# A change to a kernel

A Trainium2 kernel in raw Bass. Each change is traced through the code before it is run; then its result is given, and at the end why.

## The inputs

The reference program's inputs, by name, type and shape:

~~~text
x: float32 [32, 64, 256]
ctx_1024: float32 [32, 64, 128]
L0_xattn_Wq: float32 [256, 256]
L0_xattn_bq: float32 [256]
L0_xattn_Wk: float32 [128, 256]
L0_xattn_bk: float32 [256]
L0_xattn_Wv: float32 [128, 256]
L0_xattn_bv: float32 [256]
L0_xattn_Wkv_dca: float32 [128, 512]
L0_xattn_bkv_dca: float32 [512]
L0_xattn_qn_w: float32 [16]
L0_xattn_qn_b: float32 [16]
L0_xattn_kn_w: float32 [16]
L0_xattn_kn_b: float32 [16]
L0_xattn_kn_dca_w: float32 [16]
L0_xattn_kn_dca_b: float32 [16]
L0_xattn_Wo: float32 [256, 256]
L0_xattn_bo: float32 [256]
L0_ffn_gate_weight: float32 [32, 256]
L0_ffn_gate_up_proj: float32 [32, 192, 256]
L0_ffn_down_proj: float32 [32, 256, 96]
L0_ffn_layer_alpha: float32 []
~~~

## The kernel

This version passes the check below. Parts that the changes do not touch are left out, as marked.

~~~python
import numpy as np
import concourse.bass as bass
from concourse import mybir
from concourse.bass import ds
F32 = mybir.dt.float32
F32R = mybir.dt.float32r
ALU = mybir.AluOpType
ACT = mybir.ActivationFunctionType
AX = mybir.AxisListType.X
P = 128
BATCH, SEQ, D = 32, 64, 256
TOKENS = BATCH * SEQ
CTX, DCA = 128, 16
MAIN = SEQ - DCA
HEADS, HD = 16, 16
HC = HEADS // 2
RT = 4
EXPERTS, INTER, TOP_K = 32, 96, 8
TAU = 0.05
LN_EPS, HEAD_EPS = 1e-5, 1e-6
GROUP = 512
GROUPS = TOKENS // GROUP
PAIRS = GROUP // P
KC = D // P
CHUNKS = EXPERTS * INTER // P
SLOTS = 3
CREDIT = 3
LAG = 2
ROUTER_AT = 5
AHEAD_SPLIT = 4
W_Q, B_Q, PART_K = 0, 512, 768
W_KM, W_KD, B_K, PART_V = 768, 1024, 1280, 1536
W_VM, W_VD, B_V, W_O, B_O, W_G, W_END = 1536, 1792, 2048, 2304, 2816, 3072, 3136
C_ID, C_ODD, C_ALL, C_KIND, C_END = 0, 128, 130, 258, 386
PAR_QW, PAR_QB, PAR_K, PAR_ALPHA, PAR_END = 0, 1, 2, 6, 7
def build(nc, x, yT, w_attn, consts, params, w_up, w_down, out, c_dram):
    place = [nc.sbuf_base + (-nc.sbuf_base) % 64]
    top = nc.sbuf_usable_end
    def at(cursor, name, shape, dt=F32):
        size = int(np.prod(shape[1:])) * 4
        t = nc.alloc_sbuf_tensor_at(name, shape, dt, offset=cursor[0])
        cursor[0] += size + (-size) % 32
        assert cursor[0] <= top, (name, cursor[0], top)
        return t
# ... lines 45 to 63 left out
    a1 = [place[0]]
    w_hi = at(a1, "w_hi", [P, W_O], F32R)
    w_lo = at(a1, "w_lo", [P, W_O], F32R)
    ones_kind = at(a1, "ones_kind", [P, P], F32R)
    y_raw = at(a1, "y_raw", [P, TOKENS])
# ... lines 69 to 97 left out
    ln = at(both, "ln", [P, 2, PAIRS])
    rl = at(both, "rl", [P, 2, PAIRS])
    nw = at(both, "nw", [P, 3, PAIRS * HEADS])
    rt = at(both, "rt", [P, 5, PAIRS, EXPERTS])
    r8 = at(both, "r8", [P, 5, PAIRS, TOP_K])
    r1 = at(both, "r1", [P, 5, PAIRS])
    combined = at(both, "combined", [P, GROUPS * PAIRS, EXPERTS])
    experts_major = kn[0:EXPERTS, 0:GROUP // D, :].rearrange("p a d -> p (a d)")
    F2 = nc.alloc_psum_tensor("F2", [P, 2, 512], F32)
    M2 = nc.alloc_psum_tensor("M2", [P, 2, 512], F32)
    S4 = nc.alloc_psum_tensor("S4", [P, 4, 512], F32)
    CT = S4[0:EXPERTS, 3, :]
    LATE = S4[:, 2:4, :]
    LAST = GROUPS - 1
    PER = dict(
        x_in=16, var1=1, seed1=1, xn=4, xT=2, x_hi=2, x_lo=2, y_hi=2, y_lo=2, q=2, k=2,
        q_sq=2, k_sq=2, ssq=4, seed2=2, qn=2, kn=2, qT=2, kT=2, qT_sb=2, k_diag=2, v=4, v_diag=4,
        s=4, s_sub=4, s_exp=4, s_rcp=4, prob=4, pT=8, pT_sb=8, ctx=4, c_hi=2, c_lo=2, o=2, res=2, var2=1,
        seed3=1, xn2=4, x2T=2, x2_hi=2, x2_lo=2, logitT=1, logitT_sb=1, logit=1, l_sub=1, l_exp=1, kept=1, comb=1, keep=32,
        dve=0,
    )
    sems = {n: nc.alloc_semaphore(f"s_{n}") for n in PER}
    s_cT, s_c_sb, s_c_out = (nc.alloc_semaphore(n) for n in ("s_cT", "s_c_sb", "s_c_out"))
    s_const, s_y_raw, s_wq, s_w, s_centred, s_w_hi, s_w_lo, s_ones, s_zero_y, s_raw, s_ln, s_hold, s_late_ln, s_late_dve = (
        nc.alloc_semaphore(n) for n in
        ("s_const", "s_y_raw", "s_wq", "s_w", "s_centred", "s_w_hi", "s_w_lo", "s_ones", "s_zero_y", "s_raw", "s_ln",
         "s_hold", "s_late_ln", "s_late_dve"))
    DVE_LINKS = 27
    LN_PER = 4
    AHEAD = dict(v=1, s=1, s_sub=1, ctx=1, res=1, l_sub=1, qT=1, v_diag=1 + 1, prob=1, o=1 + 2, keep=1)
    def per_group(engine, g):
        def wait(name, n):
            assert n > 0 or n + AHEAD[name] > 0
            engine.wait_ge(sems[name], g * PER[name] + n + AHEAD.get(name, 0))
        return wait
    def splits(hi, lo):
        return ((hi, 0), (hi, 1), (lo, 0))
    def pipeline(engine, steps, *chains, setup={}, late=(), between={}):
        for g in (-2, -1):
            for step, lead in steps:
                if g + lead >= 0:
                    step(g + lead)
                    if g == -2 and step in setup:
                        setup[step]()
        before = [c.n for c in chains]
        with engine.Fori(0, GROUPS - 2) as g:
            for c in chains:
                c.base = g * c.per_round
            for step, lead in steps:
                step(g + lead)
            for c, n in zip(chains, before):
                assert c.n - n == c.per_round, (c.n - n)
        for c, n in zip(chains, before):
            c.base, c.n = 0, n + (GROUPS - 2) * c.per_round
        for g in (GROUPS - 2, GROUPS - 1):
            for step, lead in steps:
                if g + lead < GROUPS and not (g == LAST and step in late):
                    step(g + lead)
                for further, group in between.get((g, step), ()):
                    further(group)
    class Chain:
        def __init__(self, engine, sem, per_round):
            self.engine, self.sem, self.per_round, self.n, self.base = engine, sem, per_round, 0, 0
        def mark(self, ins):
            self.n += 1
            ins.then_inc(self.sem, 1)
            return self.n
        def need(self, n):
            self.engine.wait_ge(self.sem, self.base + n)
        def link(self, ins):
            self.need(self.mark(ins))
    def keep_x2(engine, g):
        per_group(engine, g)("x2_lo", 2)
        for keep, part in ((x2_hi, f_hi), (x2_lo, f_lo)):
            engine.dma_start(keep[:].bitcast(F32)[:, :, ds(g * GROUP, GROUP)], part[:].bitcast(F32))\
                .then_inc(sems["keep"], 16)
    def tensor_steps(pe, o_banks, x2_banks):
        T = nc.tensor
        def split_product(dst, left, right, first, last):
            T.matmul(dst, left[0], right[0], start=first, stop=False)
            T.matmul(dst, left[0], right[1], start=False, stop=False)
            return T.matmul(dst, left[1], right[0], start=False, stop=last)
        def project(dst_banks, bias, w_col, name):
            hi, lo = (wo_hi, wo_lo) if name == "o" else (w_hi, w_lo)
            for j in range(2):
                if name == "o":
# ... lines 184 to 192 left out
        def transposes(wait, name_in, per, src, dst, name_out, free=None):
            for c in range(KC):
                if free:
                    free(c)
                for p in range(PAIRS):
                    if c == 0 and p % per == 0:
                        wait(name_in, p // per + 1)
                    ins = T.transpose(dst[:, c, p * P:(p + 1) * P], src[:, p, c * P:(c + 1) * P], ident)
                ins.then_inc(sems[name_out], 1)
        wait_o = [None]
        def project_o(g):
            wait_o[0] = per_group(pe, g)
            wait_o[0]("s_sub", 4)
            project(o_banks, B_O - W_O, 0, "o")
        def x2_transposes(g):
            transposes(per_group(pe, g), "xn2", 1, kn, x2_banks, "x2T")
        def logits(g):
            wait = per_group(pe, g)
            wait("x2_lo", 2)
            for c in range(KC):
                w = slice(W_G - W_O + c * EXPERTS, W_G - W_O + (c + 1) * EXPERTS)
                ins = split_product(x2_banks[0:EXPERTS, 0, :], (wo_hi[:, w], wo_lo[:, w]),
                                    (f_hi[:, c, :], f_lo[:, c, :]), c == 0, c == KC - 1)
            ins.then_inc(sems["logitT"], 1)
        def logit_transposes(g):
            per_group(pe, g)("logitT_sb", 1)
            pe.sem_inc(s_hold, 1)
            for p in range(PAIRS):
                ins = T.transpose(x2_banks[:, 1, p * EXPERTS:(p + 1) * EXPERTS], experts_major[:, p * P:(p + 1) * P],
                                  ident[0:EXPERTS, 0:EXPERTS])
            ins.then_inc(sems["logit"], 1)
        def combined_transposes(g):
            pe.wait_ge(sems["comb"], g + 1)
            if g:
                pe.wait_ge(s_c_sb, g)
            for p in range(PAIRS):
                ins = T.transpose(CT[:, p * P:(p + 1) * P], combined[:, g * PAIRS + p, :], ident)
            ins.then_inc(s_cT, 1)
        return (split_product, project, transposes), (project_o, x2_transposes, logits, logit_transposes, combined_transposes)
    def scalar_steps(act, lns, x2_banks):
        A = nc.scalar
        def seed(src, tmp, dst, scale, eps_col, name):
            lns.link(A.activation(tmp, src, ACT.Ln, scale=scale, bias=eps[:, eps_col:eps_col + 1]))
            A.activation(dst, tmp, ACT.Exp, scale=-0.5).then_inc(sems[name], 1)
        def seed3(g):
            wait = per_group(act, g)
            wait("var2", 1)
            seed(mv[:, 1, :, 1], ln[:, 1, :], rl[:, 1, :], 1.0, 0, "seed3")
        def x2_high(g):
            wait = per_group(act, g)
            for c in range(KC):
                wait("x2T", c + 1)
                A.activation(f_hi[:, c, :], x2_banks[:, c, :], ACT.Copy).then_inc(sems["x2_hi"], 1)
        def copy_logits(g):
            per_group(act, g)("logitT", 1)
            A.activation(experts_major, x2_banks[0:EXPERTS, 0, :], ACT.Copy).then_inc(sems["logitT_sb"], 1)
        def logit_exp(g):
            wait = per_group(act, g)
            wait("l_sub", 1)
            A.activation(rt[:, 0], rt[:, 0], ACT.Exp).then_inc(sems["l_exp"], 1)
        def copy_combined(g, dst):
            act.wait_ge(s_cT, g + 1)
            A.activation(dst, CT, ACT.Copy).then_inc(s_c_sb, 1)
        return seed, (seed3, x2_high, copy_logits, logit_exp), copy_combined
    def vector_steps(dve, chain, o_banks, x2_banks):
        V = nc.vector
        lk = chain.link
        def hold():
            dve.sem_inc(s_hold, 1)
        def newton(var, scale, e, y, n):
            v, t = nw[:, 1, 0:n], nw[:, 2, 0:n]
            V.tensor_scalar(v, var, scale, e, ALU.mult, ALU.add)
            lk(V.tensor_tensor(t, y, y, ALU.mult))
            lk(V.tensor_tensor(t, t, v, ALU.mult))
            lk(V.tensor_scalar(t, t, -0.5, 1.5, ALU.mult, ALU.add))
            lk(V.tensor_tensor(y, y, t, ALU.mult))
# ... lines 269 to 277 left out
        def apply_norm(dst, g, i, wait, var_name, seed_name, out_name):
# ... lines 279 to 281 left out
            for p in range(PAIRS):
                V.tensor_scalar(dst[:, p, :], x1[:, ds(g * PAIRS + p, 1), :].rearrange("p a d -> p (a d)"),
                                mv[:, i, p, 0:1], rl[:, i, p:p + 1], ALU.subtract, ALU.mult)\
                    .then_inc(sems[out_name], 1)
        def residual(g):
            wait = per_group(dve, g)
            for j in range(2):
# ... lines 289 to 293 left out
            moments(g, 1, "var2")
        def norm2(g):
            apply_norm(kn, g, 1, per_group(dve, g), "var2", "seed3", "xn2")
        def x2_low(g):
            wait = per_group(dve, g)
            for c in range(KC):
                wait("x2_hi", c + 1)
                V.tensor_tensor(f_lo[:, c, :], x2_banks[:, c, :], f_hi[:, c, :].bitcast(F32), ALU.subtract)\
                    .then_inc(sems["x2_lo"], 1)
        L = x2_banks[:, 1, 0:PAIRS * EXPERTS].rearrange("p (a e) -> p a e", e=EXPERTS)
        wide = [P, PAIRS, EXPERTS]
        def col(i):
            return r1[:, i, :].unsqueeze(2).broadcast_to(wide)
        def router_max(g):
            wait = per_group(dve, g)
            wait("logit", 1)
            lk(V.tensor_reduce(r1[:, 0, :], L, axis=AX, op=ALU.max))
            V.tensor_tensor(rt[:, 0], L, col(0), ALU.subtract).then_inc(sems["l_sub"], 1)
        marked, weight, active, fallback = rt[:, 1], rt[:, 2], rt[:, 3], rt[:, 4]
        top, top_w, scaled, is_max, candidate = (r8[:, i] for i in range(5))
        alpha = par[:, PAR_ALPHA:PAR_ALPHA + 1]
        def router_keep(g):
            per_group(dve, g)("l_exp", 1)
            V.tensor_copy(combined[:, ds(g * PAIRS, PAIRS), :], rt[:, 0]).then_inc(sems["kept"], 1)
        def of_group(g):
            return combined[:, g * PAIRS:(g + 1) * PAIRS, :]
        def router_top(g):
# ... lines 321 to 330 left out
            lk(V.reciprocal(r1[:, 1, :], r1[:, 1, :]))
            in_top = chain.mark(V.tensor_tensor(top_w, top, r1[:, 1, :].unsqueeze(2).broadcast_to([P, PAIRS, TOP_K]),
                                                ALU.mult))
            all_w = chain.mark(V.tensor_tensor(weight, e, col(1), ALU.mult))
            chain.need(in_top)
            in_top = chain.mark(V.tensor_scalar(scaled, top_w, alpha, None, ALU.mult))
            chain.need(all_w)
            V.tensor_scalar(active, weight, alpha, TAU, ALU.mult, ALU.is_ge)
            chain.need(in_top)
        def router_fallback(g):
            e = of_group(g)
            lk(V.tensor_reduce(r1[:, 2, :], scaled, axis=AX, op=ALU.max))
            in_top = chain.mark(V.tensor_tensor(is_max, scaled, r1[:, 2, :].unsqueeze(2)
                                                .broadcast_to([P, PAIRS, TOP_K]), ALU.is_equal))
            V.tensor_scalar(r1[:, 3, :], r1[:, 2, :], TAU, None, ALU.is_lt)
            chain.need(in_top)
            in_top = chain.mark(V.tensor_tensor(is_max, is_max, top, ALU.mult))
            V.scalar_tensor_tensor(active, marked, 0.0, active, ALU.is_lt, ALU.mult)
            chain.need(in_top)
            lk(V.tensor_reduce(candidate[:, :, 0:1], is_max, axis=AX, op=ALU.max))
            hold()
# ... lines 352 to 354 left out
        def router_weights(g):
# ... lines 356 to 361 left out
            V.tensor_tensor(of_group(g), active, col(4), ALU.mult).then_inc(sems["comb"], 1)
        return (newton, moments, apply_norm), (residual, norm2, x2_low, router_max, router_keep, router_top, router_fallback, router_weights)
    with nc.Block() as block:
        @block.sync
        def _(sp):
            for name, n in AHEAD.items():
                sp.sem_inc(sems[name], n)
            sp.dma_start(x1[:, 0:PAIRS, :], x[:, 0:PAIRS, :]).then_inc(sems["x_in"], 16)
            sp.dma_start(con[:], consts).then_inc(s_const, 16)
            sp.dma_start(par[:], params).then_inc(s_const, 16)
            sp.dma_start(y_raw[:], yT).then_inc(s_y_raw, 16)
            for g in range(1, GROUPS):
                sp.wait_ge(sems["x_in"], 16 * g)
                sp.dma_start(x1[:, g * PAIRS:(g + 1) * PAIRS, :], x[:, g * PAIRS:(g + 1) * PAIRS, :])\
                    .then_inc(sems["x_in"], 16)
            for i in range(4):
                n = CHUNKS // 4
                sp.dma_start(up_raw[:, i * n:(i + 1) * n], w_up[:, i * n:(i + 1) * n]).then_inc(s_raw, 16)
            with sp.Fori(0, LAST) as g:
                keep_x2(sp, g)
            sp.wait_ge(s_c_sb, 1)
            sp.dma_start(c_dram[:, 0:GROUP], c_first).then_inc(s_c_out, 16)
            sp.wait_ge(sems["keep"], 32 * LAST + AHEAD["keep"])
        kinds = ((0, MAIN), (MAIN, SEQ))
        @block.gpsimd
        def _(pool):
            G = nc.gpsimd
            G.memset(v_diag[:], 0.0)
            for t in (*y_hi, *y_lo):
                last = G.memset(t[:].bitcast(F32), 0.0)
            last.then_inc(s_zero_y, 1)
            pool.wait_ge(s_zero_y, 1)
            pool.wait_ge(s_y_raw, 16)
            def context_low(g):
                wait = per_group(pool, g)
                y = y_raw[:, ds(g * GROUP, GROUP)].rearrange("p (a b s) -> p a b s", b=2, s=SEQ)
                for i, (a, b) in enumerate(kinds):
                    wait("y_hi", i + 1)
                    for t, n in ((0, 2), (2, 1)):
                        ins = G.tensor_tensor(y_lo[i][:, :, t:t + n, a:b], y[:, :, 0:n, a:b],
                                              y_hi[i][:, :, t:t + n, a:b].bitcast(F32), ALU.subtract)
                    ins.then_inc(sems["y_lo"], 1)
            def normalise(p):
                def step(g):
                    wait = per_group(pool, g)
                    wait("s_rcp", p + 1)
                    for i, (a, b) in enumerate(kinds):
                        t = prob[p % 2][:, :, a:b]
                        ins = G.tensor_tensor(t, t, sm[:, p % 2, i, :].unsqueeze(2).broadcast_to([P, HEADS, b - a]),
                                              ALU.mult)
                    ins.then_inc(sems["prob"], 1)
                return step
            pipeline(pool, [(context_low, 1), (normalise(2), 0), (normalise(3), 0), (normalise(0), 1),
                            (normalise(1), 1)])
        @block.scalar
        def _(act):
            A = nc.scalar
            act.dma_start(w_raw[:, 0:PART_K], w_attn[:, 0:PART_K]).then_inc(s_wq, 16)
            act.dma_start(w_raw[:, PART_K:], w_attn[:, PART_K:]).then_inc(s_w, 16)
            A.preload_act_table_set("natural_log_exp_and_others")
            act.wait_ge(s_const, 32)
            A.activation(ones_all[:], con[:, C_ALL:C_ALL + P], ACT.Copy).then_inc(s_ones, 1)
            A.activation(ones_kind[:], con[:, C_KIND:C_KIND + P], ACT.Copy).then_inc(s_ones, 1)
            def weights_high():
                act.wait_ge(s_centred, 1)
                A.activation(w_hi[:, 0:PART_K], w_raw[:, 0:PART_K], ACT.Copy).then_inc(s_w_hi, 1)
                act.wait_ge(s_w, 16)
                A.activation(w_hi[:, PART_V:], w_raw[:, PART_V:W_O], ACT.Copy)
                A.activation(wo_hi[:], w_raw[:, W_O:], ACT.Copy).then_inc(s_w_hi, 1)
                act.wait_ge(s_centred, 2)
                A.activation(w_hi[:, PART_K:PART_V], w_raw[:, PART_K:PART_V], ACT.Copy).then_inc(s_w_hi, 1)
                act.wait_ge(s_y_raw, 16)
                act.wait_ge(s_zero_y, 1)
            lns = Chain(act, s_ln, 4)
            seed, late, copy_combined = scalar_steps(act, lns, M2)
            seed3, x2_high, copy_logits, logit_exp = late
            def context_high(g):
                wait = per_group(act, g)
                y = y_raw[:, ds(g * GROUP, GROUP)].rearrange("p (a b s) -> p a b s", b=2, s=SEQ)
                wait("v", 0)
                for i, (a, b) in enumerate(kinds):
                    for t, n in ((0, 2), (2, 1)):
                        ins = A.activation(y_hi[i][:, :, t:t + n, a:b], y[:, :, 0:n, a:b], ACT.Copy)
                    ins.then_inc(sems["y_hi"], 1)
            def seed1(g):
                wait = per_group(act, g)
                wait("var1", 1)
                seed(mv[:, 0, :, 1], ln[:, 0, :], rl[:, 0, :], 1.0, 0, "seed1")
            def x_high(g):
                wait = per_group(act, g)
                wait("o", -2)
                for c in range(KC):
                    wait("xT", c + 1)
                    A.activation(f_hi[:, c, :], F2[:, c, :], ACT.Copy).then_inc(sems["x_hi"], 1)
            def squares(i):
                def step(g):
                    wait = per_group(act, g)
                    name = "qk"[i]
                    for j in range(2):
                        wait(name, j + 1)
                        if i:
                            wait("ssq", j + 1)
                        A.activation(sq[j][:], F2[:, j, :], ACT.Square).then_inc(sems[name + "_sq"], 1)
                return step
            def seed2(i):
                def step(g):
                    wait = per_group(act, g)
                    wait("ssq", 2 * i + 2)
                    seed(ss[:, i, :], nw[:, 0, :], rs[:, i, :], 1.0 / HD, 1, "seed2")
                return step
            def queries(g):
                wait = per_group(act, g)
                wait("s", 0)
                for c in range(KC):
                    wait("qT", c + 1)
                    A.activation(qT[:, c, :], F2[:, c, :], ACT.Identity, scale=par[:, PAR_QW:PAR_QW + 1],
                                 bias=par[:, PAR_QB:PAR_QB + 1]).then_inc(sems["qT_sb"], 1)
# ... lines 479 to 485 left out
                            ins = A.activation(k_diag[:, c, :, e, a:b], src, ACT.Identity,
                                               scale=par_k[:, e, 2 * i:2 * i + 1], bias=par_k[:, e, 2 * i + 1:2 * i + 2])
                    ins.then_inc(sems["k_diag"], 1)
            def diagonal_v(p):
                def step(g):
                    wait = per_group(act, g)
                    wait("v", p + 1)
                    wait("ctx", 0)
                    v = F2[:, p % 2, :].rearrange("p (t h e d) -> p t h e d", t=2, e=2, d=HD)
                    A.activation(v_diag[0:SEQ, 2 * p:2 * p + 2, :, 0, :], v[0:SEQ, :, :, 0, :], ACT.Copy)
                    A.activation(v_diag[SEQ:P, 2 * p, :, 1, :], v[SEQ:P, 1, :, 1, :], ACT.Copy)
                    A.activation(v_diag[SEQ:P, 2 * p + 1, :, 1, :], v[SEQ:P, 0, :, 1, :], ACT.Copy).then_inc(sems["v_diag"], 1)
                return step
            def exps(p):
                def step(g):
                    wait = per_group(act, g)
                    wait("s_sub", p + 1)
                    t = prob[p % 2][:].rearrange("p h s -> p (h s)")
                    A.activation(t, t, ACT.Exp, scale=HD ** -0.5).then_inc(sems["s_exp"], 1)
                return step
            def copy_pT(p, j):
                def step(g):
                    wait = per_group(act, g)
                    wait("ctx", max(p - 1, 0))
                    wait("pT", 2 * p + j + 1)
                    A.activation(pT[p % 2][:, 4 * j:4 * j + 4, :].rearrange("p a b -> p (a b)"),
                                 M2[:, 0, :], ACT.Copy).then_inc(sems["pT_sb"], 1)
                return step
            def ctx_high(j):
                def step(g):
                    wait = per_group(act, g)
                    wait("ctx", 2 * j + 2)
                    wait("keep", 0)
                    A.activation(f_hi[:, :, j * 256:(j + 1) * 256].rearrange("p c (a t) -> p a c t", t=P),
                                 M2[:, 1, :].rearrange("p (a c t) -> p a c t", c=KC, t=P), ACT.Copy)\
                        .then_inc(sems["c_hi"], 1)
                return step
            pipeline(act, [
                (squares(0), 1), (copy_pT(0, 0), 0), (copy_pT(0, 1), 0), (seed2(0), 1), (copy_pT(1, 0), 0),
                (context_high, 1), (exps(2), 0), (copy_pT(1, 1), 0), (queries, 1), (ctx_high(0), 0),
                (exps(3), 0), (squares(1), 1), (copy_pT(2, 0), 0), (seed2(1), 1), (copy_pT(2, 1), 0),
                (copy_pT(3, 0), 0), (copy_pT(3, 1), 0), (ctx_high(1), 0), (seed1, 2), (keys, 1), (diagonal_v(0), 1), (diagonal_v(1), 1), (diagonal_v(2), 1), (diagonal_v(3), 1),
                (seed3, 0), (x_high, 2), (exps(0), 1), (x2_high, 0), (copy_logits, 0), (logit_exp, 0), (exps(1), 1)], lns, setup={x_high: weights_high}, late=late)
            copy_combined(0, c_first)
        @block.vector
        def _(dve):
            V = nc.vector
            chain = Chain(dve, sems["dve"], DVE_LINKS)
            lk = chain.link
            (newton, moments, apply_norm), late = vector_steps(dve, chain, S4, M2)
            residual, norm2, x2_low, router_max, router_keep, *router = late
            V.memset(r8[:, 4], -3.0)
            V.memset(eps[:, 0:1], LN_EPS)
            V.memset(eps[:, 1:2], HEAD_EPS)
            dve.wait_ge(s_zero_y, 1)
            def centre(a, b):
                n = (b - a) // HD
                v = w_raw[:, a:b].rearrange("p (h d) -> p h d", d=HD)
                mean = ss[:, 0, 0:n]
                lk(V.tensor_reduce(mean, v, axis=AX, op=ALU.add))
                lk(V.tensor_scalar(mean, mean, 1.0 / HD, None, ALU.mult))
                V.tensor_tensor(v, v, mean.unsqueeze(2).broadcast_to([P, n, HD]), ALU.subtract).then_inc(s_centred, 1)
            def weights_low(hi, lo, a, b, made, bias, base=0):
                dve.wait_ge(s_w_hi, made)
                t, c = slice(a - base, b - base), slice(bias - base, bias - base + D)
                lk(V.tensor_tensor(lo[:, t], w_raw[:, a:b], hi[:, t].bitcast(F32), ALU.subtract))
                for r in (32, 96):
                    ins = V.tensor_copy(hi[r:r + 1, c], lo[r:r + 1, c])
                ins.then_inc(s_w_lo, 1)
            def centre_queries():
                dve.wait_ge(s_wq, 16)
                centre(0, PART_K)
            def prepare_weights():
                weights_low(w_hi, w_lo, 0, PART_K, 1, B_Q)
                dve.wait_ge(s_const, 32)
                for e in range(2):
                    V.tensor_scalar(par_k[:, e, :], par[:, PAR_K:PAR_K + 4], con[:, C_ODD + e:C_ODD + e + 1], None,
                                    ALU.mult)
                dve.wait_ge(s_w, 16)
                dve.wait_ge(s_centred, 1)
                centre(PART_K, PART_V)
                weights_low(w_hi, w_lo, PART_V, W_O, 2, B_V)
                weights_low(wo_hi, wo_lo, W_O, W_END, 2, B_O, W_O)
                weights_low(w_hi, w_lo, PART_K, PART_V, 3, B_K)
            def norm1(g):
                wait = per_group(dve, g)
                wait("x_in", 16)
                moments(g, 0, "var1")
            def norm1_apply(g):
                wait = per_group(dve, g)
                wait("qT", 0)
                apply_norm(xn, g, 0, wait, "var1", "seed1", "xn")
            def x_low(c):
                def step(g):
                    wait = per_group(dve, g)
                    wait("x_hi", c + 1)
                    V.tensor_tensor(f_lo[:, c, :], F2[:, c, :], f_hi[:, c, :].bitcast(F32), ALU.subtract)\
                        .then_inc(sems["x_lo"], 1)
                return step
            def square_sums(i):
                def step(g):
                    wait = per_group(dve, g)
                    for j in range(2):
                        wait("qk"[i] + "_sq", j + 1)
                        V.tensor_reduce(ss[:, i, j * 32:(j + 1) * 32], sq[j][:].rearrange("p (h d) -> p h d", d=HD),
                                        axis=AX, op=ALU.add).then_inc(sems["ssq"], 1)
                return step
            def head_norm(i):
                dst, name = ((xn, "qn"), (kn, "kn"))[i]
                def step(g):
                    wait = per_group(dve, g)
                    wait("seed2", i + 1)
                    newton(ss[:, i, :], 1.0 / HD, HEAD_EPS, rs[:, i, :], PAIRS * HEADS)
                    for j in range(2):
                        V.tensor_tensor(dst[:, 2 * j:2 * j + 2, :].rearrange("p a (h d) -> p (a h) d", d=HD),
                                        F2[:, j, :].rearrange("p (h d) -> p h d", d=HD),
                                        rs[:, i, 32 * j:32 * j + 32].unsqueeze(2).broadcast_to([P, 32, HD]), ALU.mult)\
                            .then_inc(sems[name], 1)
                return step
            def keys_read(g):
                per_group(dve, g)("kT", 2)
            def subtract_max(p):
                def step(g):
                    wait = per_group(dve, g)
                    wait("s", p + 1)
                    wait("pT", 2 * (p - 1)) if p >= 2 else None
                    wait("s_sub", max(p - 1, 0))
                    S = S4[:, :, 0:256].rearrange("p r (h s) -> p r h s", s=SEQ)
                    four = prob[p % 2][:].rearrange("p (r h) s -> p r h s", r=RT)
                    for i, (a, b) in enumerate(kinds):
                        ins = V.tensor_reduce(mx[:, p % 2, i, :].rearrange("p (r h) -> p r h", r=RT), S[:, :, :, a:b],
                                              axis=AX, op=ALU.max)
                    lk(ins)
                    for i, (a, b) in enumerate(kinds):
                        m = mx[:, p % 2, i, :].rearrange("p (r h) -> p r h", r=RT).unsqueeze(3)
                        ins = V.tensor_tensor(four[:, :, :, a:b], S[:, :, :, a:b],
                                              m.broadcast_to([P, RT, HEADS // RT, b - a]), ALU.subtract)
                    ins.then_inc(sems["s_sub"], 1)
                return step
            def sums(p):
                def step(g):
                    wait = per_group(dve, g)
                    wait("s_exp", p + 1)
                    wait("prob", max(p - 1, 0))
                    for i, (a, b) in enumerate(kinds):
                        ins = V.tensor_reduce(sm[:, p % 2, i, :], prob[p % 2][:, :, a:b], axis=AX, op=ALU.add)
                    lk(ins)
                    V.reciprocal(sm[:, p % 2], sm[:, p % 2]).then_inc(sems["s_rcp"], 1)
                return step
            def ctx_low(j):
                def step(g):
                    wait = per_group(dve, g)
                    wait("c_hi", j + 1)
                    V.tensor_tensor(f_lo[:, :, j * 256:(j + 1) * 256].rearrange("p c (a t) -> p a c t", t=P),
                                    M2[:, 1, :].rearrange("p (a c t) -> p a c t", c=KC, t=P),
                                    f_hi[:, :, j * 256:(j + 1) * 256].bitcast(F32)
                                    .rearrange("p c (a t) -> p a c t", t=P),
                                    ALU.subtract).then_inc(sems["c_lo"], 1)
                return step
            x_low1 = x_low(1)
            sums_3 = sums(3)
            between = {(LAST, sums_3): [(step, 0) for step in router]}
            pipeline(dve, [(square_sums(0), 1), (subtract_max(2), 0), (head_norm(0), 1), (subtract_max(3), 0), (sums(2), 0), (ctx_low(0), 0), (sums_3, 0), (square_sums(1), 1), (norm1, 2), (head_norm(1), 1), (ctx_low(1), 0), (norm1_apply, 2), (residual, 0), (x_low(0), 2), (keys_read, 1), (norm2, 0), (x_low1, 2), (subtract_max(0), 1), (sums(0), 1), (x2_low, 0), (subtract_max(1), 1), (router_max, 0), (router_keep, 0), (sums(1), 1)], chain, setup={norm1_apply: centre_queries, x_low1: prepare_weights},
                late=late, between=between)
        @block.tensor
        def _(pe):
            T = nc.tensor
            pe.wait_ge(s_const, 32)
            (split_product, project, transposes), late = tensor_steps(pe, S4, M2)
            project_o, x2_transposes, logits, logit_transposes, combined_transposes = late
            def query_weights():
                pe.wait_ge(s_ones, 2)
                pe.wait_ge(s_w_lo, 1)
            def other_weights():
                pe.wait_ge(s_w_lo, 4)
            def x_transposes(g):
                wait = per_group(pe, g)
                transposes(wait, "xn", 1, xn, F2, "xT", lambda c: wait("v_diag", c - 1))
            def project_q(g):
                wait = per_group(pe, g)
                wait("x_lo", 2)
                project(F2, B_Q, W_Q, "q")
            def q_transposes(g):
                transposes(per_group(pe, g), "qn", 2, xn, F2, "qT")
            def context(dst, rows, bias, cols):
                T.matmul(dst, ones_kind[:], w_hi[:, bias:bias + D], start=True, stop=False)
                for i, w in enumerate(cols):
                    ins = split_product(dst, (rows(y_hi[i]), rows(y_lo[i])),
                                        (w_hi[:, w:w + D], w_lo[:, w:w + D]), False, i == 1)
                return ins
            def project_k(g):
                wait = per_group(pe, g)
                wait("y_lo", 2)
                for j in range(2):
                    wait("qT_sb", j + 1)
                    for p in (2 * j, 2 * j + 1):
                        ins = context(F2[:, j, (p % 2) * D:(p % 2 + 1) * D],
                                      lambda t: t[:, p, 0:2, :].rearrange("p a s -> p (a s)"), B_K, (W_KM, W_KD))
                    ins.then_inc(sems["k"], 1)
            def k_transposes(g):
                transposes(per_group(pe, g), "kn", 2, kn, F2, "kT")
            def project_v(p):
                def step(g):
                    wait = per_group(pe, g)
                    if p < 2:
                        wait("k_diag", p + 1)
                    else:
                        wait("v_diag", p - 1)
                    for b in range(2):
                        ins = context(F2[:, p % 2, b * D:(b + 1) * D],
                                      lambda t: t[:, p, b:b + 2, :].rearrange("p a s -> p (a s)"), B_V, (W_VM, W_VD))
                    ins.then_inc(sems["v"], 1)
                return step
            def scores(p):
                def step(g):
                    wait = per_group(pe, g)
                    if p == 0:
                        wait("k_diag", 2)
                        wait("qT_sb", 2)
                        wait("res", 0)
                    else:
                        wait("s_sub", p)
                    for c in range(KC):
                        for b in range(2):
                            for r in range(RT):
                                t = p * P + b * SEQ
                                f = slice(32 * r, 32 * r + 32)
                                ins = T.matmul(S4[b * SEQ:(b + 1) * SEQ, r, c * P:(c + 1) * P], qT[f, c, t:t + SEQ],
                                               k_diag[f, c, 2 * p + b, :, :].rearrange("p e s -> p (e s)"),
                                               start=True, stop=True)
                    ins.then_inc(sems["s"], 1)
                return step
            def p_transposes(p, j):
                def step(g):
                    wait = per_group(pe, g)
                    if j == 0:
                        wait("prob", p + 1)
                    if p == 0 and j == 0:
                        wait("l_sub", 0)
                    else:
                        wait("pT_sb", 2 * p + j)
                    flat = prob[p % 2][:].rearrange("p h s -> p (h s)")
                    for i in range(4):
                        n = 4 * j + i
                        ins = T.transpose(M2[:, 0, i * P:(i + 1) * P], flat[:, n * P:(n + 1) * P], ident)
                    ins.then_inc(sems["pT"], 1)
                return step
            def attend(p):
                def step(g):
                    wait = per_group(pe, g)
                    if p == 0:
                        wait("v_diag", 4)
                    if p == 2:
                        wait("c_lo", 1)
                    wait("pT_sb", 2 * p + 2)
                    for b in range(2):
                        for n in range(HC):
                            r, c = n // KC, n % KC
                            col = ((p % 2) * KC + c) * P + b * SEQ
                            ins = T.matmul(M2[32 * r:32 * r + 32, 1, col:col + SEQ],
                                           v_diag[:, 2 * p + b, RT * c + r].rearrange("p e d -> p (e d)"),
                                           pT[p % 2][:, n, b * SEQ:(b + 1) * SEQ], start=True, stop=True)
                    ins.then_inc(sems["ctx"], 1)
                return step
            pipeline(pe, [
                (p_transposes(0, 0), 0), (scores(2), 0), (p_transposes(0, 1), 0), (p_transposes(1, 0), 0),
                (attend(0), 0), (p_transposes(1, 1), 0), (scores(3), 0), (q_transposes, 1), (attend(1), 0),
                (project_k, 1), (p_transposes(2, 0), 0), (p_transposes(2, 1), 0), (p_transposes(3, 0), 0),
                (attend(2), 0), (p_transposes(3, 1), 0), (attend(3), 0), (k_transposes, 1), (project_o, 0),
                (project_v(0), 1), (project_v(1), 1), (project_v(2), 1), (project_v(3), 1),
                (x_transposes, 2), (scores(0), 1), (project_q, 2), (x2_transposes, 0), (scores(1), 1),
                (logits, 0), (logit_transposes, 0)], setup={x_transposes: query_weights, project_q: other_weights}, late=late)
            pe.wait_ge(sems["s_sub"], 4 * GROUPS + AHEAD["s_sub"])
            combined_transposes(0)
    made = ("gate", "up", "silu", "scaled", "h", "h_hi", "h_lo", "down", "dn_hi", "dn_lo")
    ev = {n: nc.alloc_semaphore(f"e_{n}") for n in made}
    s_cb = [nc.alloc_semaphore(f"e_cb{i}") for i in range(SLOTS)]
    s_dn = [nc.alloc_semaphore(f"e_dn{i}") for i in range(SLOTS)]
    s_split, s_split_lo, s_acc_sb, s_yT, s_y, s_out = (nc.alloc_semaphore(f"e_{n}") for n in
                                                      ("split", "split_lo", "acc_sb", "yT", "y", "out"))
    G8 = [F2[:, 0, :], F2[:, 1, :]]
    U8 = [M2[:, 0, :], M2[:, 1, :]]
    ACC, YT = S4[:, 0:2, :], S4[:, 2:4, :]
    def waits(engine):
        def wait(name, g, j, back=0):
            engine.wait_ge(ev[name], g * CHUNKS + j + (1 + CREDIT - back))
        return wait
    with nc.Block() as block2:
        @block2.sync
        def _(sp):
            for sem in (s_acc_sb, s_yT, s_y, s_out):
                sp.sem_inc(sem, 1)
            def loads(g):
                sp.wait_ge(s_c_out, g * 16 + 16)
                sp.sem_inc(s_hold, 1)
                def triple(m):
                    for r in range(SLOTS):
                        c = g * CHUNKS + m * SLOTS + r
                        sp.wait_ge(ev["scaled"], c + (1 + CREDIT - SLOTS))
                        cut = (96, 64, 32)[r]
                        for e, a, b in ((r, 0, cut), (r + 1, cut, P)):
                            src = c_dram[ds(m * 4 + e, 1), ds(g * GROUP, GROUP)].broadcast_to([b - a, GROUP])
                            sp.dma_start(cb[r][a:b, :], src).then_inc(s_cb[r], 16)
                        sp.wait_ge(ev["dn_lo"], c + (1 + CREDIT - SLOTS))
                        sp.dma_start(dn_raw[r][:], w_down[ds(m * SLOTS + r, 1), :, :].rearrange("a p d -> (a p) d"))\
                            .then_inc(s_dn[r], 16)
                with sp.Fori(0, CHUNKS // SLOTS) as m:
                    triple(m)
            loads(0)
            with sp.Fori(1, GROUPS) as g:
                loads(g)
            sp.wait_ge(s_out, 16 * GROUPS + 1)
        def run(engine, body, finish, late={}):
            def chunks(g, first):
                for j in range(CHUNKS):
                    body(g, j, g * (CHUNKS // SLOTS) + (j // SLOTS + 1), first)
                    for step, group in (late.get(j, ()) if first else ()):
                        step(group)
                    if not first and j in (LAG - 1, LAG, LAG + 2):
                        finish(g - 1, j, False)
            chunks(0, True)
# ... lines 807 to 811 left out
        def _(pool):
            G = nc.gpsimd
            wait = waits(pool)
            for name in ("scaled", "dn_lo"):
                pool.sem_inc(ev[name], CREDIT)
            def body(g, j, fills, first):
                r = j % SLOTS
                wait("silu", g, j)
                pool.wait_ge(s_cb[r], fills * 32)
                G.tensor_tensor(hid[r][:], hid[r][:], cb[r][:], ALU.mult).then_inc(ev["scaled"], 1)
                wait("dn_hi", g, j)
                wait("down", g, j, SLOTS)
                G.tensor_tensor(dn_lo[r][:], dn_raw[r][:], dn_hi[r][:].bitcast(F32), ALU.subtract)\
                    .then_inc(ev["dn_lo"], 1)
            run(pool, body, lambda g, j, last: None)
        @block2.scalar
        def _(act):
            A = nc.scalar
            wait = waits(act)
            for name in ("silu", "h_hi", "dn_hi"):
                act.sem_inc(ev[name], CREDIT)
            act.wait_ge(s_raw, 64)
            def split_high(j):
                if j < CHUNKS:
                    A.activation(up_hi[:, j].rearrange("p k g f -> p (k g f)"),
                                 up_raw[:, j].rearrange("p k g f -> p (k g f)"), ACT.Copy).then_inc(s_split, 1)
            for j in range(AHEAD_SPLIT):
                split_high(j)
            _, (seed3, x2_high, copy_logits, logit_exp), copy_combined = scalar_steps(act, Chain(act, s_late_ln, 1), LATE)
            seed3(LAST)
            act.wait_ge(s_c_out, 16)
            A.preload_act_table_set("silu_and_others")
            def body(g, j, fills, first):
                r = j % SLOTS
                wait("down", g, j, SLOTS)
                act.wait_ge(s_dn[r], fills * 16)
                A.activation(dn_hi[r][:], dn_raw[r][:], ACT.Copy).then_inc(ev["dn_hi"], 1)
                wait("gate", g, j)
                wait("h_lo", g, j, SLOTS)
                A.activation(hid[r][:], G8[j % 2], ACT.Silu).then_inc(ev["silu"], 1)
                wait("h", g, j)
                wait("down", g, j, 2)
                A.activation(h_hi[j % 2][:], hid[r][:], ACT.Copy).then_inc(ev["h_hi"], 1)
                if first:
                    split_high(j + AHEAD_SPLIT)
            def finish(g, j, last):
                if j == LAG - 1:
                    wait("down", g, CHUNKS - 1)
                    act.wait_ge(s_yT, g * 2 + 1)
                    A.activation(acc_sb[:, 0, :], ACC[:, 0, :], ACT.Copy).then_inc(s_acc_sb, 1)
                if j == LAG + 2:
                    act.wait_ge(s_y, g * 2 + 3)
                    act.dma_start(out[:, ds(g * PAIRS, PAIRS), :], y_out[:]).then_inc(s_out, 16)
            def store_combined(g):
                if g > 1:
                    act.wait_ge(s_c_out, 16 * g)
                copy_combined(g, experts_major)
                act.wait_ge(s_c_sb, g + 1)
                act.dma_start(c_dram[:, g * GROUP:(g + 1) * GROUP], experts_major).then_inc(s_c_out, 16)
            steps = {2: [(x2_high, LAST)], 3: [(lambda g: keep_x2(act, g), LAST)], 4: [(copy_logits, LAST)], 7: [(logit_exp, LAST)]}
            for g in range(1, GROUPS):
                steps[ROUTER_AT + 6 * g] = [(store_combined, g)]
            run(act, body, finish, steps)
        @block2.vector
        def _(dve):
            V = nc.vector
            wait = waits(dve)
            for name in ("h", "h_lo"):
                dve.sem_inc(ev[name], CREDIT)
            def split_low(j):
                if j < CHUNKS:
                    dve.wait_ge(s_split, j + 1)
                    V.tensor_tensor(up_lo[:, j].rearrange("p k g f -> p (k g f)"),
                                    up_raw[:, j].rearrange("p k g f -> p (k g f)"),
                                    up_hi[:, j].bitcast(F32).rearrange("p k g f -> p (k g f)"),
                                    ALU.subtract).then_inc(s_split_lo, 1)
            for j in range(2):
                split_low(j)
            _, (residual, *late) = vector_steps(dve, Chain(dve, s_late_dve, 0), LATE, LATE)
            residual(LAST)
            for j in range(2, AHEAD_SPLIT):
                split_low(j)
            def body(g, j, fills, first):
                r = j % SLOTS
                wait("scaled", g, j)
                wait("up", g, j)
                V.tensor_tensor(hid[r][:], U8[j % 2], hid[r][:], ALU.mult).then_inc(ev["h"], 1)
                wait("h", g, j)
                wait("h_hi", g, j)
                wait("down", g, j, 2)
                V.tensor_tensor(h_lo[j % 2][:], hid[r][:], h_hi[j % 2][:].bitcast(F32), ALU.subtract)\
                    .then_inc(ev["h_lo"], 1)
                if first:
                    split_low(j + AHEAD_SPLIT)
            def finish(g, j, last):
                if j == LAG - 1:
                    wait("down", g, CHUNKS - 1)
                    dve.wait_ge(s_yT, g * 2 + 1)
                    V.tensor_copy(acc_sb[:, 1, :], ACC[:, 1, :]).then_inc(s_acc_sb, 1)
                if j == LAG:
                    dve.wait_ge(s_out, g * 16 + 1)
                    for i in range(2):
                        dve.wait_ge(s_yT, g * 2 + i + 2)
                        V.tensor_tensor(y_out[:, 2 * i:2 * i + 2, :], YT[:, i, :].rearrange("p (a d) -> p a d", d=D),
                                        x1[:, ds(g * PAIRS + 2 * i, 2), :], ALU.add).then_inc(s_y, 1)
            norm2, x2_low, router_max, router_keep, *router = late
            steps = {0: [(norm2, LAST)], 2: [(x2_low, LAST)], 6: [(router_max, LAST)], 8: [(router_keep, LAST)]}
            for g in range(1, GROUPS):
                for i, step in enumerate(router):
                    steps[ROUTER_AT + 6 * (g - 1) + 2 * i] = [(step, g)]
            run(dve, body, finish, steps)
        @block2.tensor
        def _(pe):
            T = nc.tensor
            wait = waits(pe)
            for name in ("gate", "up", "down"):
                pe.sem_inc(ev[name], CREDIT)
            def up(g, j):
                for i, (dst, name, free) in enumerate(((G8[j % 2], "gate", "silu"), (U8[j % 2], "up", "h"))):
                    wait(free, g, j, 2)
                    for c in range(KC):
                        t = ds(g * GROUP, GROUP)
                        hi, lo = up_hi[:, j, c, i, :], up_lo[:, j, c, i, :]
                        T.matmul(dst, hi, x2_hi[:, c, t], start=c == 0, stop=False)
                        T.matmul(dst, hi, x2_lo[:, c, t], start=False, stop=False)
                        ins = T.matmul(dst, lo, x2_hi[:, c, t], start=False, stop=c == KC - 1)
                    ins.then_inc(ev[name], 1)
            def down(g, j):
                first, last = j == 0, j == CHUNKS - 1
                wait("h_lo", g, j)
                wait("dn_lo", g, j)
                r = j % SLOTS
                if first:
                    pe.wait_ge(s_acc_sb, g * 2 + 1)
                for m in range(KC):
                    f = slice(m * P, (m + 1) * P)
                    T.matmul(ACC[:, m, :], dn_hi[r][:, f], h_hi[j % 2][:], start=first, stop=False)
                    T.matmul(ACC[:, m, :], dn_hi[r][:, f], h_lo[j % 2][:], start=False, stop=False)
                    ins = T.matmul(ACC[:, m, :], dn_lo[r][:, f], h_hi[j % 2][:], start=False, stop=last)
                ins.then_inc(ev["down"], 1)
            def body(g, j, fills, first):
                if first:
                    pe.wait_ge(s_split_lo, j + 1)
                up(g, j)
                if j >= LAG:
                    down(g, j - LAG)
                elif not first:
                    down(g - 1, CHUNKS + j - LAG)
            def finish(g, j, last):
                if last and j < LAG:
                    down(g, CHUNKS + j - LAG)
                if j == LAG:
                    pe.wait_ge(s_acc_sb, g * 2 + 3)
                    pe.wait_ge(s_y, g * 2 + 1)
                    for p in range(PAIRS):
                        for m in range(KC):
                            ins = T.transpose(YT[:, p // 2, ((p % 2) * KC + m) * P:((p % 2) * KC + m + 1) * P],
                                              acc_sb[:, m, p * P:(p + 1) * P], ident)
                        if p % 2:
                            ins.then_inc(s_yT, 1)
            _, (project_o, x2_transposes, logits, logit_transposes, combined_transposes) = tensor_steps(pe, LATE, LATE)
            project_o(LAST)
            steps = {2: [(x2_transposes, LAST)], 4: [(logits, LAST)], 6: [(logit_transposes, LAST)],
                     CHUNKS - 1: [(lambda g: pe.wait_ge(sems["keep"], 32 * GROUPS + AHEAD["keep"]), LAST)]}
            for g in range(1, GROUPS):
                steps[ROUTER_AT + 6 * g] = [(combined_transposes, g)]
            run(pe, body, finish, steps)
def kernel(**inputs):
# ... lines 980 to 982 left out
    def rows(t, n):
        return t.reshape(n, P, -1).transpose(1, 0, 2).reshape(P, -1)
    kv = np.concatenate([a["Wk"], a["Wv"]], axis=1).reshape(CTX, HEADS, 2, HD)
    b_kv = np.concatenate([a["bk"], a["bv"]]).reshape(HEADS, 2, HD)
    def bias(main, dca=0.0):
        t = np.zeros((P, D), np.float32)
        t[[0, 32]], t[[64, 96]] = main, dca
        return t
# ... lines 991 to 1004 left out
    for i, n in enumerate(("qn_w", "qn_b", "kn_w", "kn_b", "kn_dca_w", "kn_dca_b")):
        params[:, i] = np.tile(a[n], HC)
# ... lines 1007 to 1016 left out
    aps = {n: nc.dram_tensor(n, t.shape, F32, kind="ExternalInput").ap() for n, t in arrays.items()}
    out = nc.dram_tensor("out", (TOKENS, D), F32, kind="ExternalOutput").ap()
    c_dram = nc.dram_tensor("c_dram", (EXPERTS, TOKENS), F32, kind="Internal").ap()
# ... lines 1020 to 1024 left out
~~~

## The check

Each version is built for the chip and then run in the instruction-level simulator with its race detector on. The run must end, and the outputs must be finite and agree with the reference within bounds. A version can fail by a data race, a semaphore race, a deadlock, NaN or inf, wrong values, a read of memory that it has not written, or a refusal by the build. The simulator fills memory that was never written with NaN and refuses most reads of bytes that still belong to an earlier tile.

## Change 1, to the kernel above

~~~diff
--- before.py
+++ after.py
@@ -137,7 +137,7 @@
             for step, lead in steps:
                 if g + lead >= 0:
                     step(g + lead)
-                    if g == -2 and step in setup:
+                    if g + lead == 0 and step in setup:
                         setup[step]()
         before = [c.n for c in chains]
         with engine.Fori(0, GROUPS - 2) as g:
@@ -422,6 +422,8 @@
             act.wait_ge(s_const, 32)
             A.activation(ones_all[:], con[:, C_ALL:C_ALL + P], ACT.Copy).then_inc(s_ones, 1)
             A.activation(ones_kind[:], con[:, C_KIND:C_KIND + P], ACT.Copy).then_inc(s_ones, 1)
+            def raw_weights_read():
+                act.wait_ge(s_w_lo, 4)
             def weights_high():
                 act.wait_ge(s_centred, 1)
                 A.activation(w_hi[:, 0:PART_K], w_raw[:, 0:PART_K], ACT.Copy).then_inc(s_w_hi, 1)
@@ -525,7 +527,7 @@
                 (context_high, 1), (exps(2), 0), (copy_pT(1, 1), 0), (queries, 1), (ctx_high(0), 0),
                 (exps(3), 0), (squares(1), 1), (copy_pT(2, 0), 0), (seed2(1), 1), (copy_pT(2, 1), 0),
                 (copy_pT(3, 0), 0), (copy_pT(3, 1), 0), (ctx_high(1), 0), (seed1, 2), (keys, 1), (diagonal_v(0), 1), (diagonal_v(1), 1), (diagonal_v(2), 1), (diagonal_v(3), 1),
-                (seed3, 0), (x_high, 2), (exps(0), 1), (x2_high, 0), (copy_logits, 0), (logit_exp, 0), (exps(1), 1)], lns, setup={x_high: weights_high}, late=late)
+                (seed3, 0), (x_high, 2), (exps(0), 1), (x2_high, 0), (copy_logits, 0), (logit_exp, 0), (exps(1), 1)], lns, setup={x_high: weights_high, context_high: raw_weights_read}, late=late)
             copy_combined(0, c_first)
         @block.vector
         def _(dve):
@@ -564,9 +566,10 @@
                 dve.wait_ge(s_w, 16)
                 dve.wait_ge(s_centred, 1)
                 centre(PART_K, PART_V)
+            def prepare_further_weights():
+                weights_low(w_hi, w_lo, PART_K, PART_V, 3, B_K)
                 weights_low(w_hi, w_lo, PART_V, W_O, 2, B_V)
                 weights_low(wo_hi, wo_lo, W_O, W_END, 2, B_O, W_O)
-                weights_low(w_hi, w_lo, PART_K, PART_V, 3, B_K)
             def norm1(g):
                 wait = per_group(dve, g)
                 wait("x_in", 16)
@@ -642,10 +645,11 @@
                                     .rearrange("p c (a t) -> p a c t", t=P),
                                     ALU.subtract).then_inc(sems["c_lo"], 1)
                 return step
-            x_low1 = x_low(1)
+            x_low1, head_norm_q = x_low(1), head_norm(0)
             sums_3 = sums(3)
             between = {(LAST, sums_3): [(step, 0) for step in router]}
-            pipeline(dve, [(square_sums(0), 1), (subtract_max(2), 0), (head_norm(0), 1), (subtract_max(3), 0), (sums(2), 0), (ctx_low(0), 0), (sums_3, 0), (square_sums(1), 1), (norm1, 2), (head_norm(1), 1), (ctx_low(1), 0), (norm1_apply, 2), (residual, 0), (x_low(0), 2), (keys_read, 1), (norm2, 0), (x_low1, 2), (subtract_max(0), 1), (sums(0), 1), (x2_low, 0), (subtract_max(1), 1), (router_max, 0), (router_keep, 0), (sums(1), 1)], chain, setup={norm1_apply: centre_queries, x_low1: prepare_weights},
+            pipeline(dve, [(square_sums(0), 1), (subtract_max(2), 0), (head_norm_q, 1), (subtract_max(3), 0), (sums(2), 0), (ctx_low(0), 0), (sums_3, 0), (square_sums(1), 1), (norm1, 2), (head_norm(1), 1), (ctx_low(1), 0), (norm1_apply, 2), (residual, 0), (x_low(0), 2), (keys_read, 1), (norm2, 0), (x_low1, 2), (subtract_max(0), 1), (sums(0), 1), (x2_low, 0), (subtract_max(1), 1), (router_max, 0), (router_keep, 0), (sums(1), 1)], chain, setup={norm1_apply: centre_queries, x_low1: prepare_weights,
+                              head_norm_q: prepare_further_weights},
                 late=late, between=between)
         @block.tensor
         def _(pe):
@@ -754,7 +758,7 @@
                 (attend(2), 0), (p_transposes(3, 1), 0), (attend(3), 0), (k_transposes, 1), (project_o, 0),
                 (project_v(0), 1), (project_v(1), 1), (project_v(2), 1), (project_v(3), 1),
                 (x_transposes, 2), (scores(0), 1), (project_q, 2), (x2_transposes, 0), (scores(1), 1),
-                (logits, 0), (logit_transposes, 0)], setup={x_transposes: query_weights, project_q: other_weights}, late=late)
+                (logits, 0), (logit_transposes, 0)], setup={x_transposes: query_weights, q_transposes: other_weights}, late=late)
             pe.wait_ge(sems["s_sub"], 4 * GROUPS + AHEAD["s_sub"])
             combined_transposes(0)
     made = ("gate", "up", "silu", "scaled", "h", "h_hi", "h_lo", "down", "dn_hi", "dn_lo")
~~~

### Trace

1. Hunks in order.
   - `pipeline`: the setup condition goes from `g == -2` to `g + lead == 0`.
   - scalar: new `raw_weights_read`, which waits `s_w_lo` >= 4.
   - scalar pipeline: this is attached after `context_high`.
   - vector: `prepare_weights` now ends after `centre(PART_K, PART_V)`. A new `prepare_further_weights` makes the three other `weights_low` calls in the order K, V, O/G. They touch `w_raw`, `w_hi`, `w_lo`, `wo_hi`, `wo_lo` and `s_w_lo`.
   - vector pipeline: `head_norm(0)` is named `head_norm_q`, and its setup is the new function.
   - tensor: `other_weights` (`s_w_lo` >= 4) moves from after `project_q` to after `q_transposes`.

2. Does each setup fire exactly once? The prologue has g = -2 and -1. A lead-2 step reaches 0 at g = -2 and 1 at g = -1, so `norm1_apply`, `x_low1`, `x_high` and `x_transposes` fire as before. A lead-1 step is skipped at g = -2 because -1 < 0, and reaches 0 at g = -1. So `head_norm_q`, `context_high` and `q_transposes` each fire once there. Lead-0 steps never run in the prologue. The objects in the lists are the dictionary keys: `x_low1, head_norm_q = x_low(1), head_norm(0)`.

3. Chain counts. The moved `lk` calls are still made before `before = [c.n for c in chains]`, with base 0. The total in n is unchanged, three marks having moved past those of `head_norm_q`. The loop assertion of 27 sees only loop steps, and no setup runs there. Each `need` follows its own mark, so the values rise in program order.

4. Semaphore values by hand at g = -2.
   - Vector runs `norm1(0)`, `norm1_apply(0)`, then `centre_queries` (`s_centred` = 1), `x_low(0)` and `x_low1`. Then `weights_low(..., 1, B_Q)` takes `s_w_lo` to 1, `par_k` is written, and `centre(PART_K, PART_V)` takes `s_centred` to 2.
   - Scalar runs `seed1(0)`, `x_high(0)` and `weights_high`: `s_w_hi` 1 after `s_centred` 1, 2 after `s_w`, 3 after `s_centred` 2.
   - Tensor runs `x_transposes(0)`, `query_weights` (`s_ones` 2, `s_w_lo` 1) and `project_q(0)`. Its `x_lo` 2 and `s_w_lo` 1 are both supplied without the further weights.

5. Semaphore values at g = -1, asked as a cycle: can scalar's new wait block what vector needs before the further weights? Vector runs `square_sums(0)` (needs `q_sq` 1 and 2), then `head_norm_q(0)` (needs `seed2` 1), then the three `weights_low`. In the scalar list `squares(0)` and `seed2(0)` both stand before `context_high`, whose own waits are `v` 0 with AHEAD 1. So `q_sq` and `seed2` are out before the new wait. The vector calls ask `s_w_hi` 3, 2, 2, and 3 was reached at g = -2. `s_w_lo` goes 2, 3, 4 with nothing further asked of scalar, and scalar resumes at `queries`.

6. Tensor at g = -1: `q_transposes(0)` needs `qn` 1 and 2, made by `head_norm_q` before its setup. Then `s_w_lo` >= 4 is supplied by step 5. Next is `project_k`, with `y_lo` 2 and `qT_sb`. `qT_sb` needs `queries`, which is past scalar's wait and needs `qT` from `q_transposes`, whose increment precedes `other_weights`. No cycle.

7. Are weights read too early? `project_q(0)` now runs with `s_w_lo` possibly only 1, but that was so before as well: setup is called after the step. Its columns are named by `project(F2, B_Q, W_Q, "q")`, 0 to 768. The body of `project` is partly left out. The first readers of B_K, W_KM, B_V and W_VM are `context` calls in `project_k` and `project_v`, both after `other_weights`. `project_o`, the wo reader, starts at group 0 later.

8. Do the reordered calls read finished data? The K call reads `w_raw[:, 768:1536]`, centred by vector. `made` = 3 comes from scalar after it waited `s_centred` 2, so the centring has completed and `w_hi` K is written. V and O wait 2, already passed, and scalar's high copies for them lie before its increment 2. The bias rows 32 and 96 are written in B_K, B_V and B_O columns. Each copy follows the `lk` on its `lo` write, and no other engine touches those columns before 4.

9. `ss` is shared by `centre` (`ss[:, 0, 0:48]`) and `square_sums(0)` (`ss[:, 0, 0:64]`). Formerly weights work stood between them. Is the last mean read closed now? `square_sums(0)` waits `q_sq` 1. Scalar's square comes after `weights_high`, which waited `s_centred` 2, an increment on that very read. Closed. The further calls do not use `ss`, so `head_norm_q` and they do not disturb each other.

10. `w_raw` now lives into g = -1. Who might write over its bytes before the reads end? The layout is left out, so the writers are listed.
   - `squares(0)` writes `sq` after `q` only. That was already unordered with vector's later `w_raw` reads before the change, so a passing kernel cannot have them overlap.
   - `context_high` and `context_low` write `y_hi` and `y_lo`, which gpsimd zeroed at the start while `w_raw` was being loaded.
   - `head_norm_q` writes `xn`, already written by `norm1_apply(0)` before the old reads.
   - `square_sums` writes `ss`, used while centring `w_raw`.

11. That leaves `rs` and `nw`, written by `seed2(0)` and `newton`. These formerly came after all `w_raw` reads (through `ssq`) and now come before. `nw` is allocated from the `both` cursor beside `ln` and `rl`; where `rs` lies is not shown. Nothing printed puts either on `w_raw`, though this is the one ordering that the change loosens with no visible closing line.

12. The larger writers are `queries` (`qT`), `squares(1)`, `keys` (`k_diag`), `exps` and `copy_pT`. All stand after `raw_weights_read` on scalar, which covers exactly an overlay on `w_raw`. `subtract_max(0)` writes `prob` on vector later in g = -1. Each `w_raw` read in `weights_low` is passed by its `lk` wait, so it has completed. gpsimd's `normalise(0)` follows through `s_rcp`. `diagonal_v` writes `v_diag`, memset at the start, and also follows scalar's wait.

13. `par_k` is still written in `prepare_weights`. `keys` now follows `s_w_lo` 4 on scalar directly, a later vector increment. The `keys` body is partly left out, but this wait covers it.

14. `s_w_lo` has one incrementing engine, never clears, and its thresholds 1 and 4 are met by counts in vector order, so no foreign increment can satisfy them. No operand shape or memory changes, so legality stays as it was.

15. Weighing: no cycle, no early weight read, and unchanged chain counts. The riskiest new access is the later read of `w_raw` against the overlaid attention buffers, closed by `act.wait_ge(s_w_lo, 4)` before `queries`. The residue is the unseen placement of `rs`. The forecast is a pass.

Verdict before the run: it passes the check (chance of passing: 88 in 100).

### Result

The version passed the check.

## Why change 1 passed

A near version failed with a data race:

~~~text
RaceCondition: Single-core race (core 0)
WRITE(qT_88) without proper synchronization with prior op READ(w_raw_92) which is DVE instruction #43, but this WRITE is only synchronized with DVE instructions through #42.
Prior Instruction I-804 : DVE TensorTensor wait:S[s_w_hi]>=3 out=[dt.float32r@w_lo_78_set+768:[[2304, 128], [1, 768]]] in=[dt.float32@w_raw_92_set+768:[[3136, 128], [1, 768]], dt.float32@w_hi_77_set+768:[[2304, 128], [1, 768]]] op=AluOpType.subtract  update:S[s_dve]++1
[cut]
~~~

From that version to this one:

~~~diff
--- before.py
+++ after.py
@@ -423,4 +423,6 @@
             A.activation(ones_all[:], con[:, C_ALL:C_ALL + P], ACT.Copy).then_inc(s_ones, 1)
             A.activation(ones_kind[:], con[:, C_KIND:C_KIND + P], ACT.Copy).then_inc(s_ones, 1)
+            def raw_weights_read():
+                act.wait_ge(s_w_lo, 4)
             def weights_high():
                 act.wait_ge(s_centred, 1)
@@ -526,5 +528,5 @@
                 (exps(3), 0), (squares(1), 1), (copy_pT(2, 0), 0), (seed2(1), 1), (copy_pT(2, 1), 0),
                 (copy_pT(3, 0), 0), (copy_pT(3, 1), 0), (ctx_high(1), 0), (seed1, 2), (keys, 1), (diagonal_v(0), 1), (diagonal_v(1), 1), (diagonal_v(2), 1), (diagonal_v(3), 1),
-                (seed3, 0), (x_high, 2), (exps(0), 1), (x2_high, 0), (copy_logits, 0), (logit_exp, 0), (exps(1), 1)], lns, setup={x_high: weights_high}, late=late)
+                (seed3, 0), (x_high, 2), (exps(0), 1), (x2_high, 0), (copy_logits, 0), (logit_exp, 0), (exps(1), 1)], lns, setup={x_high: weights_high, context_high: raw_weights_read}, late=late)
             copy_combined(0, c_first)
         @block.vector
~~~

The easiest place to break was the lifetime of `w_raw`. The change moves three `weights_low` calls behind `head_norm_q(0)`, so vector still reads `w_raw` in the round g = -1, when scalar starts writing attention buffers.

The near version lacked only `raw_weights_read` and its entry in the scalar setup. There `queries` waited for `qT`. That count comes from `q_transposes`, which had waited for `qn` from `head_norm_q`. The moved reads come after those `qn` increments on vector, so nothing orders them before the write.

The message shows this. `WRITE(qT_88)` is ordered through DVE #42 only. The prior read is #43, I-804, with `s_w_hi>=3` and column 768, which is the K call that now comes first. The reported conflict shows that `qT` shares bytes with `w_raw`, though the placement lines are left out.

In the passing kernel all these reads stood in `prepare_weights`, before `head_norm(0)` on vector, each followed by its `lk` wait, so the chain `qn` to `qT` covered them.

Here `act.wait_ge(s_w_lo, 4)` runs after `context_high(0)` and before `queries(0)`. The fourth increment follows all three moved subtractions in vector order, each already waited for. No cycle forms, because `squares(0)` and `seed2(0)` stand earlier on scalar. The deciding rule, that a write over bytes shared with another engine's earlier read needs a wait covering that read, comes from the message; the order comes from the code.

On a chip. No chip run of this version is shown, and a pass in the simulator leaves that open.

The trace in hindsight. The forecast was right. Step 12 decided it, naming `queries` (`qT`) behind the wait on `s_w_lo`; step 5 rightly closed the possible cycle. The counts hold: `s_w_lo` goes 1, then 2, 3, 4, and `s_w_hi` has reached 3 before the moved calls wait on it.

Steps 10 to 12 rested on the left-out layout, and step 10 also inferred from the passing kernel that `sq` does not overlap the reads. The near version's message confirms the `qT` overlay that step 12 only supposed. On step 11's doubt, the pass shows for the simulator that `rs` and `nw` do no visible harm to the bytes of `w_raw` that the moved calls read; it does not show where they lie. Steps 7 and 13 touched the partly left-out `project` and `keys`.

To carry over. When reads of a setup buffer are moved behind an increment that later writers wait on, check every writer that may reuse its bytes for a wait that covers the last moved read, and check that the producers the moved work depends on stand before that new wait.
